# A change to a kernel

A Trainium2 kernel in raw Bass. Each change is traced through the code before it is run; then its result is given, and at the end why.

## The inputs

From the reference program:

~~~python
kernel_name = 'mk_adaln_d2_jaxref_r8_752c05'
~~~

The reference program's inputs, by name, type and shape:

~~~text
L0_attn_x: float32 [8, 512, 128]
L0_attn_in_proj_w: float32 [772, 128]
L0_attn_conv_w: float32 [512, 4]
L0_attn_conv_b: float32 [512]
L0_attn_dt_bias: float32 [4]
L0_attn_A_log: float32 [4]
L0_attn_D: float32 [4]
L0_attn_norm_w: float32 [256]
L0_attn_out_proj_w: float32 [128, 256]
L0_ffn_gate_w: float32 [8, 128]
L0_ffn_W1: float32 [8, 128, 128]
L0_ffn_b1: float32 [8, 128]
L0_ffn_W2: float32 [8, 128, 128]
L0_ffn_b2: float32 [8, 128]
L0_c: float32 [8, 128]
L0_wmod: float32 [128, 768]
L1_attn_Wq: float32 [128, 128]
L1_attn_bq: float32 [128]
L1_attn_Wk: float32 [128, 128]
L1_attn_bk: float32 [128]
L1_attn_Wv: float32 [128, 128]
L1_attn_bv: float32 [128]
L1_attn_Wo: float32 [128, 128]
L1_attn_bo: float32 [128]
L1_ffn_Wr: float32 [8, 128]
L1_ffn_br: float32 [8]
L1_ffn_W1: float32 [8, 512, 128]
L1_ffn_b1: float32 [8, 512]
L1_ffn_W2: float32 [8, 128, 512]
L1_ffn_b2: float32 [8, 128]
L1_ffn_gamma: float32 [128]
L1_ffn_beta: float32 [128]
L1_c: float32 [8, 128]
L1_wmod: float32 [128, 768]
~~~

## The kernel

This version passes the check below. Parts that the changes do not touch are left out, as marked.

~~~python
from contextlib import ExitStack
import concourse.bass as bass
from concourse import mybir
P = 128
F32 = mybir.dt.float32
F32R = mybir.dt.float32r
I32 = mybir.dt.int32
U32 = mybir.dt.uint32
ALU = mybir.AluOpType
ACT = mybir.ActivationFunctionType
AX = mybir.AxisListType
NB = 8
SEQ = 512
NC = SEQ // P
NT = NB * NC
D = 128
DI = 256
NH = 4
HD = DI // NH
NTAP = 4
NE = 8
FF = 512
NG = FF // P
EPS = 1e-5
CAP = int(1.25 * NB * SEQ / NE)
NTOK = NB * SEQ
REGION = NTOK + P
TILES = 2 * NTOK // P + NE
ROW = D + 4
class Chip:
    def __init__(self, nc, a, ctx):
        self.nc, self.a, self.ctx = nc, a, ctx
        self.bank = [ctx.enter_context(nc.psum_tensor(f"bank{i}", [P, 512], F32)) for i in range(8)]
        self.S = {}
        self.base = {}
        self.retired = []
        sb = lambda name, shape, dt=F32: ctx.enter_context(nc.sbuf_tensor(name, shape, dt))
        self.x = sb("x", [P, NT, D])
        self.h_all = sb("h_all", [P, NB, SEQ])
        self.ident = sb("ident", [P, P])
        self.ones = sb("ones", [P, P])
        self.half_neg = sb("half_neg", [P, NC])
        self.eps = sb("eps", [P, NC])
# ... lines 44 to 46 left out
        self.gate_rows = sb("gate_rows", [P, 3, NB, D])
        self.lg = sb("lg", [P, NT, NE])
# ... lines 49 to 55 stand in the diff
        self.attn_b = sb("attn_b", [P, 2])
        self.bv = sb("bv", [P, D])
        self.bo = sb("bo", [P, D])
        self.wr = sb("wr", [P, NE])
# ... lines 60 to 73 stand in the diff
        for n in counting_on:
            old, stands_at = self.retired.pop(0) if self.retired else (None, 0)
            self.S[n] = self.S[old] if old else self.ctx.enter_context(self.nc.semaphore(n))
            self.base[n] = stands_at
    def wait(self, e, name, n):
        if not isinstance(n, int) or n > 0:
            e.wait_ge(self.S[name], n + self.base[name] if name in self.base else n)
    def alone(self, e, s):
        if not isinstance(s, int):
            e.nop(nofuse=True)
def bc3(ap, n, m):
    return ap.rearrange("p (h o) -> p h o", o=1).broadcast_to([P, n, m])
def conditioning(nc, k, a, ctx, spare):
    x, ident, ones, mod, rows0, gate_rows = k.x, k.ident, k.ones, k.mod, k.rows0, k.gate_rows
    bank, S = k.bank, k.S
    k.sems(("c_in", "x_in", "aw_in", "c_tanh", "c_dve", "c_mm", "c_mod", "c_gate", "c_row_mm", "c_ev_a", "c_ev_d", "c_set"))
    sb = lambda name, shape, dt=F32: ctx.enter_context(nc.sbuf_tensor(name, shape, dt))
# ... lines 91 to 98 left out
    def start_sp(sp):
        for dst, key in ((cT[:], "cT"), (wmod, "wmod"), (pick, "pick"), (ident[:], "ident")):
            sp.dma_start(dst, a[key]).then_inc(S["c_in"], 16)
        sp.dma_start(x[:], a["x"].rearrange("b (c p) d -> p (b c) d", p=P)).then_inc(S["x_in"], 16)
        for dst, key in ((k.attn_w, "attn_w"), (k.attn_b, "attn_b"), (k.bv, "bv"), (k.bo, "bo"), (k.wr, "wr"), (k.br, "br"), (k.iota, "iota")):
# ... lines 104 to 109 left out
    def start_act(act):
        ac = nc.scalar
# ... lines 112 to 117 left out
        for b in range(NB):
            act.wait_ge(S["c_row_mm"], 2 * b + 2)
            src = bank[2 + 2 * (b % 3)]
# ... lines 121 to 126 left out
        def step(ins):
            n[0] += 1
            ins.then_inc(S["c_dve"], 1)
            dve.wait_ge(S["c_dve"], n[0])
# ... lines 131 to 133 left out
        step(v.scalar_tensor_tensor(out=cu[:], in0=cu[:], scalar=1.0, in1=cT[:], op0=ALU.add, op1=ALU.mult))
# ... lines 135 to 140 left out
        step(v.scalar_tensor_tensor(out=gates, in0=sign, scalar=1.0, in1=size, op0=ALU.subtract, op1=ALU.mult))
# ... lines 142 to 153 left out
        t_ = nc.tensor
# ... lines 155 to 174 left out
def mixer(nc, chip, a):
    x, h_all, ident, mod, ones, lg, ix, rows0, bank, S = (
        chip.x, chip.h_all, chip.ident, chip.mod, chip.ones, chip.lg, chip.ix, chip.rows0, chip.bank, chip.S)
    half_neg, eps, wait, alone = chip.half_neg[:, 0:1], chip.eps[:, 0:1], chip.wait, chip.alone
    with ExitStack() as ctx:
        def sb(name, shape, dt=F32):
            return ctx.enter_context(nc.sbuf_tensor(name, shape, dt))
# ... lines 182 to 226 left out
        yz = sb("yz", [P, 2, DI]); ysq = sb("ysq", [P, DI]); ss = sb("ss", [P, 2, 1]); sse = sb("sse", [P, 2, 1]); rr = sb("rr", [P, 2, 1])
        yt = sb("yt", [P, 2, DI])
# ... lines 229 to 235 stand in the diff
            "d_abs", "d_exp", "d_ln", "d_dt", "d_dta", "d_da", "d_tr", "d_tz", "d_scan", "d_tr2", "d_cum", "d_mm", "d_tot",
            "s_xc", "s_tr", "s_g", "s_bc", "s_xb", "s_lt", "s_mt", "s_xdt", "s_xdw", "s_xd",
# ... lines 238 to 242 left out
        FIRST, LAST = -9, NT + 3
        def slots(e, body):
# ... lines 245 to 256 left out
        def bc3(ap, n, m):
            return ap.rearrange("p (h o) -> p h o", o=1).broadcast_to([P, n, m])
        @block.sync
        def _(sp):
            start_sp(sp)
            for dst, key in ((wstage[:, 0, :], "w_xbc"), (cwb, "conv_w"), (wz[:], "w_zdt"), (conv_b[:], "conv_b"), (dt_b[:], "dt_b"),
                             (a_log[:], "a_log"), (d_bc[:], "d_bc"), (norm_w[:], "norm_w"), (wo[:], "w_out"),
                             (gw[:], "gate_w"), (ident4[:], "ident4"), (sel[:], "sel"), (sel127[:], "sel127")):
# ... lines 265 to 270 stand in the diff
            g = nc.gpsimd
            n = [0]
            def step(ins):
                n[0] += 1
                ins.then_inc(S["set_pool"], 1)
                pool.wait_ge(S["set_pool"], n[0])
# ... lines 277 to 280 left out
            pool.wait_ge(S["w_in"], 16 * 13)
# ... lines 282 to 294 left out
            def body(s, b, c, has):
# ... lines 296 to 442 left out
            def step(ins):
                n[0] += 1
                ins.then_inc(S["set_dve"], 1)
                dve.wait_ge(S["set_dve"], n[0])
# ... lines 447 to 698 left out
    chip.retired = [(n, NT) for n in (
        "ln1_stats", "ln1_mv", "ln1_ve", "ln1_rs", "ln1_xn", "res_1", "res_2", "h_staged", "f_mm", "f_t", "z_mm", "z_act", "z_dt", "z_s",
        "s_xc", "s_tr", "s_g", "s_bc", "s_xb", "s_lt", "s_mt", "s_xdt", "s_xdw", "s_xd", "s_ymm", "s_smm", "s_sd", "s_y3", "s_yz",
        "s_ss", "s_sse", "s_rr", "t_y", "t_h2", "o_mm", "o_x", "ln2_stats", "ln2_mv", "ln2_ve", "ln2_rs", "ln2_xn",
        "r_mm", "r_lg", "r_mx", "r_mi")]
def l0_experts(nc, k, a):
    x, h_all, ones, lg, ix, bank, S = k.x, k.h_all, k.ones, k.lg, k.ix, k.bank, k.S
    wait, alone = k.wait, k.alone
    k.sems(("g_step", "g_cnt", "g_flag", "g_in", "g_sh", "g_exp", "g_comb", "g_hmm", "g_hev", "g_ymm", "g_acc", "g_gated", "g_x"))
    with ExitStack() as ctx:
        sb = lambda name, shape, dt=F32: ctx.enter_context(nc.sbuf_tensor(name, shape, dt))
# ... lines 710 to 712 left out
        w1 = sb("g_w1", [P, NE, D]); w2 = sb("g_w2", [P, NE, D]); b1 = sb("g_b1", [P, NE]); b2 = sb("g_b2", [1, NE, D])
        ht = sb("g_ht", [P, 2, SEQ]); acc = sb("g_acc_sb", [P, 2, NC, D]); gated = sb("g_gated_sb", [P, NC, D])
# ... lines 715 to 722 left out
            def step(ins):
                n[0] += 1
                ins.then_inc(S["g_step"], 1)
                dve.wait_ge(S["g_step"], n[0])
# ... lines 727 to 801 left out
        def _(pe):
# ... lines 803 to 805 left out
            with pe.If(any_expert_kept(pe)):
                pe.wait_ge(S["g_in"], 64)
                def hidden(b, e):
                    wait(pe, "g_hev", b * NE + e)
                    t_.matmul(bank[e % 2][:], w1[:, e, :], h_all[:, b, :], start=True, stop=True).then_inc(S["g_hmm"], 1)
                def sequence(b):
                    hidden(b, 0)
                    for e in range(NE):
                        wait(pe, "g_hev", b * NE + e + 1)
                        wait(pe, "g_acc", (b * NE + e) * NC)
                        for c in range(NC):
                            y = bank[4 + e % 2][:, c * P:c * P + P]
                            t_.matmul(y, ht[:, e % 2, c * P:c * P + P], w2[:, e, :], start=True, stop=False)
                            mm = t_.matmul(y, ones[0:1, :], b2[:, e, :], start=False, stop=True)
# ... lines 820 to 825 left out
def attention(nc, k, a):
    x, h_all, ident, mod, lg, bank, S = k.x, k.h_all, k.ident, k.mod, k.lg, k.bank, k.S
    wait, alone = k.wait, k.alone
# ... lines 829 to 833 left out
    with ExitStack() as ctx:
        sb = lambda name, shape, dt=F32: ctx.enter_context(nc.sbuf_tensor(name, shape, dt))
# ... lines 836 to 847 left out
        ediff = sb("ediff", [P, NC]); mk = sb("mk", [P, 2, NC, NE]); ms = sb("ms", [P, NC, NE]); rk = sb("rk", [P, NC, NE]); base = sb("base", [P, NC + 1, NE])
        mr = sb("mr", [P, 2, NC, NE]); posf = sb("posf", [P, 2, NC]); pos = sb("pos", [P, 2, NC], I32); wa = sb("wa", [P, NC])
        row = sb("row", [P, NC, 2, ROW]); scaled = sb("scaled", [P, NC, D])
        dest = sb("dest", [P, NT, 2], I32); tri = sb("tri", [P, P])
        h4_rows = h_all[:].rearrange("p b (c d) -> p (b c) d", c=NC)
        wq, wk, wv, wo = (k.attn_w[:, i, :] for i in range(4))
        block = ctx.enter_context(nc.Block())
        def run(e, body):
# ... lines 856 to 858 left out
            body(2, True, True, True, True)
            with e.Fori(3, NB - 1) as s:
                body(s, True, True, True, True)
            body(NB - 1, False, True, True, True)
            body(NB, False, False, True, True)
            body(NB + 1, False, False, False, True)
        def rows(s):
            return bass.ds(s * NC, NC)
        @block.sync
        def _(sp):
# ... lines 869 to 880 stand in the diff
            g.memset(row[:], 0.0)
            g.tensor_scalar(bq[:], k.attn_b[:, 0:1], 0.125, None, ALU.mult).then_inc(S["a_set"], 1)
            pool.wait_ge(S["a_set"], 1)
            def body(s, A, B, C, Q):
                if A:
                    wait(pool, "a_mv", NC * (s + 2))
                    g.tensor_tensor(ve_a[:], mv_a[:].rearrange("p c t -> p (c t)")[:, 1::2], k.eps[:], ALU.add).then_inc(S["a_ve"], 1)
                    wait(pool, "a_ve", s + 2)
                    g.tensor_tensor(rs_a[:], ve_a[:], k.half_neg[:], ALU.pow).then_inc(S["a_rs"], 1)
                if B:
                    wait(pool, "bo_x", s)
                    alone(pool, s)
                    g.tensor_tensor(bog[:], k.bo[:], k.gate_rows[:, 1, s, :], ALU.mult).then_inc(S["bog"], 1)
                    wait(pool, "bog", s + 1)
                    wait(pool, "a_xn", NC * (s + 1))
                    alone(pool, s)
                    g.tensor_tensor(x[:, rows(s), :], x[:, rows(s), :], bog[:].rearrange("p (o d) -> p o d", o=1).broadcast_to([P, NC, D]),
                                    ALU.add).then_inc(S["bo_x"], 1)
                    wait(pool, "op_mm", s)
                    alone(pool, s)
                    g.tensor_tensor(wog[:], wo, k.gate_rows[:, 1, s, :], ALU.mult).then_inc(S["wo_g"], 1)
                if C:
                    wait(pool, "b_mv", NC * s)
                    g.tensor_tensor(ve_b[:], mv_b[:].rearrange("p c t -> p (c t)")[:, 1::2], k.eps[:], ALU.add).then_inc(S["b_ve"], 1)
                    wait(pool, "b_ve", s)
# ... lines 906 to 912 stand in the diff
                        for i in range(2):
                            pool.indirect_dma_start(k.queue, bass.IndirectOffsetOnAxis(ap=pos[:, i, c:c + 1], axis=0),
                                                    row[:, c, i, :], None).then_inc(S["q_queued"], 16)
                if C:
                    wait(pool, "b_xn", NC * s)
                    alone(pool, s)
                    g.tensor_tensor(scaled[:], xn_b[:], k.moe_rows[:, s - 1, 1, :].rearrange("p (o d) -> p o d", o=1).broadcast_to([P, NC, D]),
                                    ALU.mult).then_inc(S["b_scaled"], 1)
                    wait(pool, "b_scaled", s)
                    wait(pool, "q_queued", 16 * 2 * NC * (s - 1))
                    alone(pool, s)
                    g.tensor_tensor(row[:, :, 0, 0:D], scaled[:], k.moe_rows[:, s - 1, 0, :].rearrange("p (o d) -> p o d", o=1).broadcast_to([P, NC, D]),
                                    ALU.add).then_inc(S["b_row"], 1)
            run(pool, body)
        @block.scalar
        def _(act):
            ac = nc.scalar
            act.wait_ge(S["a_set"], 1)
            def body(s, A, B, C, Q):
                if Q:
                    wait(act, "q_diff", s - 1)
                    ac.activation(ediff[:], ediff[:], ACT.Exp).then_inc(S["q_exp"], 1)
                if C:
                    wait(act, "ot_mm", s)
                    ac.activation(oT[:], bank[0][:], ACT.Copy).then_inc(S["ot_ev"], 1)
                if B:
                    wait(act, "q_mm", s + 1)
                    ac.activation(qT[:], bank[1][:], ACT.Identity, scale=0.125, bias=bq[:]).then_inc(S["q_ev"], 1)
                    wait(act, "k_mm", s + 1)
                    ac.activation(kT[:], bank[2][:], ACT.Identity, bias=k.attn_b[:, 1:2]).then_inc(S["k_ev"], 1)
                if Q:
                    wait(act, "b_row", s - 1)
                    alone(act, s)
                    ac.activation(row[:, :, 1, 0:D], row[:, :, 0, 0:D], ACT.Copy)
                    ac.activation(h4_rows[:, rows(s - 2), :], row[:, :, 0, 0:D], ACT.Copy).then_inc(S["b_rows"], 1)
                for c in range(NC):
                    if B:
                        wait(act, "sc_max", NC * s + c + 1)
                        ac.activation(pr[:, c, :], bank[5 + c % 2][:], ACT.Exp, bias=nmx[:, c:c + 1], accum_out=sm[:, c:c + 1]).then_inc(S["sc_exp"], 1)
                    if A and c == 1:
                        wait(act, "a_t", s + 2)
                        alone(act, s)
                        ac.activation(h3[:], bank[0][:], ACT.Identity, scale=mod[:, 1, 1, bass.ds(s + 1, 1)],
                                      bias=mod[:, 1, 0, bass.ds(s + 1, 1)]).then_inc(S["a_h"], 1)
                if C:
                    wait(act, "b_t", s)
                    alone(act, s)
                    ac.activation(h4[:], bank[1][:], ACT.Identity, scale=mod[:, 1, 4, bass.ds(s - 1, 1)],
                                  bias=mod[:, 1, 3, bass.ds(s - 1, 1)]).then_inc(S["b_h"], 1)
            run(act, body)
        @block.vector
        def _(dve):
# ... lines 965 to 968 left out
            def body(s, A, B, C, Q):
# ... lines 970 to 981 left out
                if C:
# ... lines 983 to 995 left out
                    for c in range(NC):
                        v.bn_aggr(mv_b[:, c, :], st_b[:, c, :]).then_inc(S["b_mv"], 1)
                for c in range(NC):
# ... lines 999 to 1002 left out
                    if A and c == 1:
                        wait(dve, "a_rs", s + 2)
                        wait(dve, "a_t", s + 1)
                        for c2 in range(NC):
                            v.tensor_scalar(xn_a[:, c2, :], x[:, (s + 1) * NC + c2, :], mv_a[:, c2, 0:1], rs_a[:, c2:c2 + 1],
                                            ALU.subtract, ALU.mult).then_inc(S["a_xn"], 1)
                    if C and c == 1:
                        wait(dve, "b_rs", s)
                        wait(dve, "b_t", s - 1)
                        for c2 in range(NC):
                            v.tensor_scalar(xn_b[:, c2, :], x[:, (s - 1) * NC + c2, :], mv_b[:, c2, 0:1], rs_b[:, c2:c2 + 1],
                                            ALU.subtract, ALU.mult).then_inc(S["b_xn"], 1)
                if B:
# ... lines 1016 to 1018 left out
                    wait(dve, "op_x", NC * s)
# ... lines 1020 to 1026 stand in the diff
                        wait(dve, "q_step", n[0])
                    wait(dve, "q_rank", s - 1)
# ... lines 1029 to 1032 left out
                    step(v.tensor_tensor(mr[:].rearrange("p i c e -> p i (c e)"), mk[:].rearrange("p i c e -> p i (c e)"),
                                         rk[:].rearrange("p (o c) e -> p o (c e)", o=1).broadcast_to([P, 2, NC * NE]), ALU.mult))
                    step(v.tensor_reduce(posf[:], mr[:], AX.X, ALU.add))
                    wait(dve, "q_queued", 16 * 2 * NC * (s - 2))
                    v.tensor_copy(pos[:], posf[:]).then_inc(S["q_pos"], 1)
                    v.tensor_copy(row[:, :, :, D:D + 1].bitcast(I32), dest[:, rows(s - 2), :].rearrange("p c (i o) -> p c i o", o=1)).then_inc(S["q_dest"], 1)
# ... lines 1039 to 1047 stand in the diff
                    v.tensor_tensor(lg4[:], bank[2][:, 0:NC * NE].rearrange("p (c e) -> p c e", c=NC),
                                    k.br[:].rearrange("p (o e) -> p o e", o=1).broadcast_to([P, NC, NE]), ALU.add).then_inc(S["b_lg"], 1)
# ... lines 1050 to 1057 left out
                    v.tensor_tensor(ediff[:].rearrange("p (c o) -> p c o", o=1), top[:, :, 1:2], top[:, :, 0:1], ALU.subtract).then_inc(S["q_diff"], 1)
# ... lines 1059 to 1062 left out
                    for i in range(2):
                        v.tensor_tensor(mk[:, i], topf[:, :, i:i + 1].broadcast_to([P, NC, NE]),
                                        k.iota[:].rearrange("p (o e) -> p o e", o=1).broadcast_to([P, NC, NE]), ALU.is_equal).then_inc(S["q_mask"], 1)
# ... lines 1066 to 1068 left out
            v.tensor_copy(k.filled[:], base[:, 0, :]).then_inc(S["q_filled"], 1)
            dve.wait_ge(S["q_filled"], 1)
        @block.tensor
        def _(pe):
            t_ = nc.tensor
            pe.wait_ge(S["l_in"], 48)
            def body(s, A, B, C, Q):
                if C:
                    wait(pe, "p_ev", NC * s)
                    wait(pe, "a_h", s + 1 if A or B else NB)
                    for i in range(NC):
                        mm = t_.matmul(bank[0][:], vv[:, i, :], pt[:, i, :], start=(i == 0), stop=(i == NC - 1))
                    mm.then_inc(S["ot_mm"], 1)
                if B:
                    wait(pe, "a_h", s + 1)
# ... lines 1084 to 1090 stand in the diff
                        mm = t_.matmul(bank[3][:, c * P:c * P + P], h3[:, c * P:c * P + P], wv, start=True, stop=True)
                    mm.then_inc(S["v_mm"], 1)
                if C:
# ... lines 1094 to 1096 left out
                    for c in range(NC):
                        mm = t_.matmul(bank[4][:, c * P:c * P + P], oT[:, c * P:c * P + P], wog[:], start=True, stop=True)
                    mm.then_inc(S["op_mm"], 1)
# ... lines 1100 to 1105 left out
                if A:
# ... lines 1107 to 1109 left out
                    for c in range(NC):
                        mm = t_.transpose(bank[0][:, c * P:c * P + P], xn_a[:, c, :], ident[:])
                    mm.then_inc(S["a_t"], 1)
# ... lines 1113 to 1118 left out
                if B:
                    for c in range(NC):
# ... lines 1121 to 1124 left out
                        for i in range(NC):
                            mm = t_.transpose(bank[7 if c % 2 == 0 else 3][:, i * P:i * P + P], pr[:, c, i * P:i * P + P], ident[:])
                        mm.then_inc(S["p_t"], 1)
                if C:
                    wait(pe, "b_xn", NC * s)
                    wait(pe, "q_ev", s + 1 if B else NB)
                    for c in range(NC):
                        mm = t_.transpose(bank[1][:, c * P:c * P + P], xn_b[:, c, :], ident[:])
                    mm.then_inc(S["b_t"], 1)
# ... lines 1134 to 1274 stand in the diff
            n = [0]
            def step(ins):
                n[0] += 1
# ... lines 1278 to 1285 stand in the diff
            step(v.tensor_reduce(tiles[:], over[:], AX.X, ALU.add))
            step(v.tensor_tensor_scan(ends[:], k.ones[:, 0:NE], tiles[:], 0.0, ALU.mult, ALU.add))
            step(v.tensor_scalar(skip[:], tiles[:], -float(P), float(REGION), ALU.mult, ALU.add))
            step(v.tensor_scalar(ends[:], ends[:], float(P), None, ALU.mult))
            step(v.tensor_tensor(past[:], bc3(tile_rows[:], TILES, NE), row(ends[:], TILES), ALU.is_ge))
            step(v.tensor_reduce(tile_f[:], past[:], AX.X, ALU.add))
            step(v.tensor_scalar(tile_f[:], tile_f[:], float(NE - 1), None, ALU.min))
            step(v.tensor_copy(tile_e[:], tile_f[:]))
            step(v.tensor_tensor(past[:], past[:], row(skip[:], TILES), ALU.mult))
            step(v.tensor_reduce(tile_r[:], past[:], AX.X, ALU.add))
# ... lines 1296 to 1383 stand in the diff
        mixer(nc, k, a)
# ... lines 1385 to 1389 left out
def _layouts(i):
# ... lines 1391 to 1406 left out
    return {
# ... lines 1408 to 1420 left out
        "ident": eye, "ident4": f(np.tile(eye, (1, NC))), "sel": f(sel.reshape(16, 16 * P)), "sel127": sel127,
# ... lines 1422 to 1435 left out
        "tile_rows": rep(np.arange(TILES, dtype=np.float32) * P),
# ... lines 1437 to 1453 left out
~~~

## The check

Each version is built for the chip and then run in the instruction-level simulator with its race detector on. The run must end, and the outputs must be finite and agree with the reference within bounds. A version can fail by a data race, a semaphore race, a deadlock, NaN or inf, wrong values, a read of memory that it has not written, or a refusal by the build. The simulator fills memory that was never written with NaN and refuses most reads of bytes that still belong to an earlier tile. The race detector takes semaphore waits and drains, with what follows from them, as order. Queue order serves between TensorE's matmuls and transposes, except in the row-tile case below; on another engine it does not order a compute instruction's write after an earlier compute instruction's read, whatever the distance. It also counts as data races, when nothing orders them, two engines on one PSUM bank and 32-partition quadrant, reads included; two matmuls from different row tiles of one tiling mode into one bank and quadrant; and two Pool instructions in which different Q7 cores both read or both write the same 16 partitions, the cores being counted from each operand's start partition. A wait on an engine's compute instruction covers its earlier compute instructions. Most reads of SBUF or PSUM bytes last written under another tensor's name are refused, padding included.

## Change 1, to the kernel above

~~~diff
--- before.py
+++ after.py
@@ -49,7 +49,6 @@
         self.ix = sb("ix", [P, NT, 2])
         self.iota = sb("iota", [P, NE])
         self.filled = sb("filled", [P, NE])
-        self.top_w = sb("top_w", [P, 2, NT])
         self.queue = nc.dram_tensor("queue", (NE * REGION + NE * P, ROW), F32).ap()
         self.results = nc.dram_tensor("results", (2 * NTOK + 2 * NE * P, D), F32).ap()
         self.attn_w = sb("attn_w", [P, 4, D])
@@ -60,14 +59,12 @@
         self.br = sb("br", [P, NE])
     def expert_weights(self, ctx):
         sb = lambda name, shape: ctx.enter_context(self.nc.sbuf_tensor(name, shape, F32))
-        self.w1 = sb("w1", [P, NE, FF])
+        self.w1 = sb("w1", [P, NE, FF + NG])
         self.w2 = sb("w2", [P, NE, NG, D])
-        self.b1 = sb("b1", [P, NE, FF])
         self.b2 = sb("b2", [P, NE, D])
         self.gamma, self.beta = sb("gamma", [P, D]), sb("beta", [P, D])
         self.gg, self.gb = sb("gg", [P, NB, D]), sb("gb", [P, NB, D])
-        self.starts, self.tile_rows, self.pad_at = sb("starts", [P, NE]), sb("tile_rows", [P, TILES]), sb("pad_at", [P, 1])
-        self.pad_rows = sb("pad_rows", [P, 2 * NE, ROW])
+        self.starts, self.tile_rows = sb("starts", [P, NE]), sb("tile_rows", [P, TILES])
     def sems(self, names, counting_on=()):
         for n in names:
             self.S[n] = self.ctx.enter_context(self.nc.semaphore(n))
@@ -229,7 +226,7 @@
         hc = sb("hc", [P, 2, P])
         lgc = sb("lgc", [P, 2, NE]); mx = sb("mx", [P, 2, NE]); mi = sb("mi", [P, 2, NE], U32)
         chip.sems((
-            "w_in", "set_pool", "set_dve", "set_act",
+            "w_in", "pad_in", "set_pool", "set_dve", "set_act",
             "pe_slot", "act_slot", "dve_slot", "pool_slot",
             "ln1_stats", "ln1_mv", "ln1_ve", "ln1_rs", "ln1_xn", "res_1", "res_2", "h_staged", "h_split", "h_split_hi",
             "f_mm", "f_v", "f_t", "z_mm", "z_act", "z_dt", "z_s",
@@ -265,6 +262,11 @@
                 sp.dma_start(dst, a[key]).then_inc(S["w_in"], 16)
             sp.wait_ge(S["w_in"], 16 * 13)
             sp.wait_ge(S["aw_in"], 16 * 7)
+            for e in range(NE):
+                sp.dma_start(chip.queue[e * REGION:(e + 1) * REGION, :].rearrange("(r p) w -> p r w", p=P),
+                             a["pad_rows"][:, e, :].rearrange("p (o w) -> p o w", o=1).broadcast_to([P, REGION // P, ROW])).then_inc(S["pad_in"], 16)
+            sp.dma_start(chip.queue[NE * REGION:, :].rearrange("(e p) r -> p e r", p=P), a["pad_rows"][:, NE:, :]).then_inc(S["pad_in"], 16)
+            sp.wait_ge(S["pad_in"], 16 * (NE + 1))
         @block.gpsimd
         def _(pool):
             start_pool(pool)
@@ -869,12 +871,12 @@
             for dst, key in ((dest[:], "dest"), (tri[:], "tri"), (k.filled[:], "queue_starts")):
                 sp.dma_start(dst, a[key]).then_inc(S["l_in"], 16)
             sp.wait_ge(S["l_in"], 48)
-            for dst, key in ((k.gamma, "gamma"), (k.beta, "beta"), (k.pad_rows, "pad_rows"), (k.starts, "queue_starts"), (k.tile_rows, "tile_rows"), (k.pad_at, "pad_at"),
-                             (k.w1, "w1"), (k.b1, "b1"), (k.w2, "w2"), (k.b2, "b2")):
-                sp.dma_start(dst[:], a[key]).then_inc(S["l_in"], 16)
-            sp.wait_ge(S["l_in"], 16 * 13)
-            sp.dma_start(k.queue[NE * REGION:, :].rearrange("(e p) r -> p e r", p=P), k.pad_rows[:, NE:, :]).then_inc(S["l_in"], 16)
-            sp.wait_ge(S["l_in"], 16 * 14)
+            for dst, src in ((k.gamma[:], a["gamma"]), (k.beta[:], a["beta"]), (k.starts[:], a["queue_starts"]), (k.tile_rows[:], a["tile_rows"]),
+                             (k.w1[:, :, 0:FF], a["w1"]), (k.w2[:], a["w2"]), (k.b2[:], a["b2"])):
+                sp.dma_start(dst, src).then_inc(S["l_in"], 16)
+            for e in range(NE):
+                sp.dma_start(k.w1[:, e, FF:], a["b1"][0, e].rearrange("(g p) -> p g", p=P), allow_slow_non_contiguous=True).then_inc(S["l_in"], 16)
+            sp.wait_ge(S["l_in"], 16 * 18)
         @block.gpsimd
         def _(pool):
             g = nc.gpsimd
@@ -906,7 +908,7 @@
                     g.tensor_tensor(rs_b[:], ve_b[:], k.half_neg[:], ALU.pow).then_inc(S["b_rs"], 1)
                 if Q:
                     wait(pool, "q_pos", s - 1)
-                    wait(pool, "q_dest", s - 1)
+                    wait(pool, "q_dest", 2 * (s - 1))
                     wait(pool, "b_rows", s - 1)
                     alone(pool, s)
                     for c in range(NC):
@@ -1020,7 +1022,7 @@
                     alone(dve, s)
                     v.reciprocal(rinv[:], sm[:]).then_inc(S["p_rinv"], 1)
                 if Q:
-                    n = [9 * (s - 2)]
+                    n = [8 * (s - 2)]
                     def step(ins):
                         n[0] = n[0] + 1
                         ins.then_inc(S["q_step"], 1)
@@ -1039,9 +1041,10 @@
                     wait(dve, "q_exp", s - 1)
                     v.tensor_scalar(wa[:], ediff[:], 1.0, None, ALU.add).then_inc(S["q_best"], 1)
                     wait(dve, "q_best", 2 * (s - 2) + 1)
-                    v.reciprocal(k.top_w[:, 0, rows(s - 2)], wa[:]).then_inc(S["q_best"], 1)
+                    v.reciprocal(row[:, :, 0, D + 1], wa[:]).then_inc(S["q_best"], 1)
                     wait(dve, "q_best", 2 * (s - 2) + 2)
-                    step(v.tensor_tensor(k.top_w[:, 1, rows(s - 2)], k.top_w[:, 0, rows(s - 2)], ediff[:], ALU.mult))
+                    v.tensor_tensor(row[:, :, 1, D + 1], row[:, :, 0, D + 1], ediff[:], ALU.mult).then_inc(S["q_dest"], 1)
+                    wait(dve, "q_dest", 2 * (s - 1))
                 if C:
                     wait(dve, "b_lg_mm", s)
                     alone(dve, s)
@@ -1084,7 +1087,7 @@
                     wait(pe, "b_h", s - 1)
                     t_.matmul(bank[1][:], wq, h3[:], start=True, stop=True).then_inc(S["q_mm"], 1)
                     wait(pe, "b_lg", s - 1)
-                    wait(pe, "q_step", 9 * (s - 2))
+                    wait(pe, "q_step", 8 * (s - 2))
                     t_.matmul(bank[2][:], wk, h3[:], start=True, stop=True).then_inc(S["k_mm"], 1)
                     wait(pe, "p_ev", NC * s)
                     for c in range(NC):
@@ -1134,141 +1137,116 @@
                     wait(pe, "b_h", s)
                     wait(pe, "k_ev", s + 1 if B else NB)
                     if Q:
-                        wait(pe, "q_step", 9 * (s - 2) + 6)
+                        wait(pe, "q_step", 8 * (s - 2) + 6)
                     for c in range(NC):
                         mm = t_.matmul(bank[2][:, c * NE:c * NE + NE], h4[:, c * P:c * P + P], k.wr[:], start=True, stop=True)
                     mm.then_inc(S["b_lg_mm"], 1)
             run(pe, body)
 def l1_experts(nc, k, a, out):
-    x, ident, bank, S, filled, w1, w2, b1, b2 = k.x, k.ident, k.bank, k.S, k.filled, k.w1, k.w2, k.b1, k.b2
-    wait, alone = k.wait, k.alone
+    x, ident, bank, S, filled, w1, w2, b2 = k.x, k.ident, k.bank, k.S, k.filled, k.w1, k.w2, k.b2
+    wait = k.wait
     UN = 8
-    k.sems(("e_step", "e_tab", "e_pad", "e_pads", "e_out")
-           + tuple(f"tile_in{i}" for i in range(UN)) + tuple(f"y_out{i}" for i in range(UN)) + ("y_in0", "y_in1"),
-           counting_on=("x_t", "x_ev", "h_mm", "h_ev", "ht_mm", "ht_ev", "y_mm", "y_ev",
-            "s_1", "s_2", "f_stats", "f_mv", "f_ve", "f_rs", "f_n", "f_x", "f_gg", "f_g", "f_x2"))
+    USED = 2 * NTOK // P + NE - 1
+    k.sems(("e_step", "e_tab", "e_out")
+           + tuple(f"tile_in{i}" for i in range(UN)) + tuple(f"y_out{i}" for i in range(UN)) + tuple(f"y_in{b}" for b in range(NB)),
+           counting_on=("x_t", "x_ev", "w_cp", "h_mm", "ht_a", "ht_d", "y_mm", "y_ev", "y_sc",
+            "t_sum", "f_stats", "f_mv", "f_ve", "f_rs", "f_nm", "f_n", "f_x", "f_gg", "f_g", "f_x2"))
     h4_rows = k.h_all[:].rearrange("p b (c d) -> p (b c) d", c=NC)
     with ExitStack() as ctx:
         sb = lambda name, shape, dt=F32: ctx.enter_context(nc.sbuf_tensor(name, shape, dt))
-        starts, tile_rows, pad_at, pad_rows, gg, gb = k.starts, k.tile_rows, k.pad_at, k.pad_rows, k.gg, k.gb
+        starts, tile_rows, gg, gb = k.starts, k.tile_rows, k.gg, k.gb
         count = sb("count", [P, NE]); over = sb("over", [P, NE, NT]); tiles = sb("tiles", [P, NE]); ends = sb("ends", [P, NE])
         skip = sb("skip", [P, NE]); past = sb("past", [P, TILES, NE]); tile_f = sb("tile_f", [P, TILES]); tile_e = sb("tile_e", [P, TILES], I32)
         tile_r = sb("tile_r", [P, TILES]); tile_at = sb("tile_at", [P, TILES], I32)
-        padf = sb("padf", [P, NE]); padi = sb("padi", [P, NE], I32)
-        xg = sb("xg", [P, UN, ROW]); xt = sb("xt", [P, 2, P]); hs = sb("hs", [P, 2, FF]); ht = sb("ht", [P, 2, FF]); ys = sb("ys", [P, UN, D])
-        yy = sb("yy", [P, 2, 2, NC, D]); acc = sb("acc", [P, NC, D]); tgt = sb("tgt", [P, 2, NC, D])
-        st = sb("st_f", [P, NC, 6]); mv = sb("mv_f", [P, 2, NC, 2]); ve = sb("ve_f", [P, NC]); rs = sb("rs_f", [P, 2, NC])
-        nn = sb("nn", [P, NC, D]); ng = sb("ng", [P, NC, D])
+        xg = sb("xg", [P, UN, ROW]); xt = sb("xt", [P, 2, P]); wc = sb("wc", [P, 2, FF + NG]); ht = sb("ht", [P, 2, FF])
+        ys = sb("ys", [P, UN, D]); yw = sb("yw", [P, UN, D])
+        yy = sb("yy", [P, NB, 2, NC, D])
+        st = sb("st_f", [P, 2, NC, 6]); mv = sb("mv_f", [P, 2, NC, 2]); ve = sb("ve_f", [P, 2, NC]); rs = sb("rs_f", [P, 2, NC]); nm = sb("nm_f", [P, 2, NC])
+        nn = sb("nn", [P, 2, NC, D]); ng = sb("ng", [P, 2, NC, D])
         block = ctx.enter_context(nc.Block())
-        def rounds(e, body):
-            for s in range(-2, UN):
-                body(s, s % UN, s // UN, lambda lag: 0 <= s - lag < TILES)
-            with e.Fori(1, TILES // UN - 1) as i:
-                for c in range(UN):
-                    body(i * UN + c, c, i, lambda lag: True)
-            for s in range(TILES - UN, TILES + 1):
-                body(s, s % UN, s // UN, lambda lag: 0 <= s - lag < TILES)
         def expert(e, t):
-            at = tile_e[0:1, t:t + 1] if isinstance(t, int) else tile_e[0:1, bass.ds(t, 1)]
-            return e.value_load(at, min_val=0, max_val=NE - 1)
+            return e.value_load(tile_e[0:1, t:t + 1], min_val=0, max_val=NE - 1)
         @block.sync
         def _(sp):
             sp.wait_ge(S["e_tab"], 1)
             sp.wait_ge(S["q_queued"], 16 * 2 * NT)
-            sp.wait_ge(S["e_pads"], 16 * NE)
-            def load(t, c, rnd):
-                wait(sp, f"y_out{c}", 16 * rnd)
-                at = tile_at[0:1, t:t + 1] if isinstance(t, int) else tile_at[0:1, bass.ds(t, 1)]
-                r = sp.value_load(at, min_val=0, max_val=(NE * REGION + NE * P) - P)
+            for t in range(USED):
+                c = t % UN
+                wait(sp, f"y_out{c}", 16 * (t // UN))
+                r = sp.value_load(tile_at[0:1, t:t + 1], min_val=0, max_val=(NE * REGION + NE * P) - P)
                 sp.dma_start(xg[:, c, :], k.queue[bass.ds(r, P), :]).then_inc(S[f"tile_in{c}"], 16)
             for c in range(UN):
-                load(c, c, 0)
-            with sp.Fori(1, TILES // UN) as i:
-                for c in range(UN):
-                    load(i * UN + c, c, i)
-            for c in range(UN):
-                sp.wait_ge(S[f"y_out{c}"], 16 * (TILES // UN))
+                sp.wait_ge(S[f"y_out{c}"], 16 * len(range(c, USED, UN)))
             rv = k.results[0:2 * NTOK, :].rearrange("(i t p) d -> p i t d", i=2, p=P)
             ov = out.rearrange("b (c p) d -> p (b c) d", p=P)
-            def bring(b, par, rnd):
-                wait(sp, "s_2", NC * (b - 1))
+            for b in range(NB):
                 for i in range(2):
-                    sp.dma_start(yy[:, par, i], rv[:, i, bass.ds(b * NC, NC), :]).then_inc(S[f"y_in{par}"], 16)
-            def send(b):
+                    sp.dma_start(yy[:, b, i], rv[:, i, b * NC:(b + 1) * NC, :]).then_inc(S[f"y_in{b}"], 16)
+            for b in range(NB):
                 wait(sp, "f_x2", b + 1)
-                sp.dma_start(ov[:, bass.ds(b * NC, NC), :], x[:, bass.ds(b * NC, NC), :]).then_inc(S["e_out"], 16)
-            bring(0, 0, 0)
-            bring(1, 1, 0)
-            with sp.Fori(1, NB // 2) as i:
-                for par in range(2):
-                    bring(2 * i + par, par, i)
-                    send(2 * i + par - 2)
-            send(NB - 2)
-            send(NB - 1)
+                sp.dma_start(ov[:, b * NC:(b + 1) * NC, :], x[:, b * NC:(b + 1) * NC, :]).then_inc(S["e_out"], 16)
             sp.wait_ge(S["e_out"], 16 * NB)
         @block.gpsimd
         def _(pool):
             g = nc.gpsimd
-            pool.wait_ge(S["e_pad"], 1)
-            for e in range(NE):
-                pool.indirect_dma_start(k.queue, bass.IndirectOffsetOnAxis(ap=padi[:, e:e + 1], axis=0), pad_rows[:, e, :], None).then_inc(S["e_pads"], 16)
-            def tile(s, c, i, has):
-                if has(1):
-                    cc = (c - 1) % UN
-                    wait(pool, "y_ev", s)
-                    alone(pool, s)
-                    pool.indirect_dma_start(k.results, bass.IndirectOffsetOnAxis(ap=xg[:, cc, D:D + 1].bitcast(I32), axis=0),
-                                            ys[:, cc, :], None).then_inc(S[f"y_out{cc}"], 16)
-                if c == 1 and (not isinstance(s, int) or 0 <= i < NB):
+            for t in range(USED):
+                c = t % UN
+                wait(pool, "y_sc", t + 1)
+                pool.indirect_dma_start(k.results, bass.IndirectOffsetOnAxis(ap=xg[:, c, D:D + 1].bitcast(I32), axis=0),
+                                        yw[:, c, :], None).then_inc(S[f"y_out{c}"], 16)
+                if t % UN == 1 and t // UN < NB:
+                    i = t // UN
                     g.tensor_tensor(gg[:, i, :], k.gamma[:], k.gate_rows[:, 2, i, :], ALU.mult)
                     g.tensor_tensor(gb[:, i, :], k.beta[:], k.gate_rows[:, 2, i, :], ALU.mult).then_inc(S["f_gg"], 1)
-                if c == UN // 2 and (not isinstance(s, int) or 0 <= i < NB):
+                if t % UN == UN // 2 and t // UN < NB:
+                    i = t // UN
                     wait(pool, "f_gg", i + 1)
-                    alone(pool, s)
-                    g.tensor_tensor(x[:, bass.ds(i * NC, NC), :], x[:, bass.ds(i * NC, NC), :],
+                    g.tensor_tensor(x[:, i * NC:(i + 1) * NC, :], x[:, i * NC:(i + 1) * NC, :],
                                     gb[:, i, :].rearrange("p (o d) -> p o d", o=1).broadcast_to([P, NC, D]), ALU.add).then_inc(S["f_x"], 1)
-            rounds(pool, tile)
-            pool.wait_ge(S["f_x"], NB)
-            def scale(i, par):
-                b = 2 * i + par
+            for b in range(NB):
+                q = b % 2
                 wait(pool, "f_mv", NC * (b + 1))
-                wait(pool, "f_rs", b)
-                wait(pool, "f_n", b - 1)
-                g.tensor_tensor(ve[:], mv[:, par].rearrange("p c t -> p (c t)")[:, 1::2], k.eps[:], ALU.add).then_inc(S["f_ve"], 1)
+                wait(pool, "f_nm", b - 1)
+                g.tensor_tensor(ve[:, q, :], mv[:, q].rearrange("p c t -> p (c t)")[:, 1::2], k.eps[:], ALU.add).then_inc(S["f_ve"], 1)
                 wait(pool, "f_ve", b + 1)
-                g.tensor_tensor(rs[:, par, :], ve[:], k.half_neg[:], ALU.pow).then_inc(S["f_rs"], 1)
-            def join(i, par):
-                b = 2 * i + par
-                wait(pool, "f_n", b + 1)
-                wait(pool, "f_x2", b)
-                alone(pool, i)
-                g.tensor_tensor(ng[:], nn[:], gg[:, b, :].rearrange("p (o d) -> p o d", o=1).broadcast_to([P, NC, D]), ALU.mult).then_inc(S["f_g"], 1)
-                wait(pool, "f_g", b + 1)
-                alone(pool, i)
-                g.tensor_tensor(x[:, bass.ds(b * NC, NC), :], x[:, bass.ds(b * NC, NC), :], ng[:], ALU.add).then_inc(S["f_x2"], 1)
-            scale(0, 0)
-            scale(0, 1)
-            join(0, 0)
-            with pool.Fori(1, NB // 2) as i:
-                scale(i, 0)
-                join(i - 1, 1)
-                scale(i, 1)
-                join(i, 0)
-            join(NB // 2 - 1, 1)
+                wait(pool, "f_n", NC * (b - 1))
+                g.tensor_tensor(rs[:, q, :], ve[:, q, :], k.half_neg[:], ALU.pow).then_inc(S["f_rs"], 1)
         @block.scalar
         def _(act):
             ac = nc.scalar
-            def tile(s, c, i, has):
-                p = c % 2
-                if has(-2):
-                    wait(act, "x_t", s + 3)
-                    wait(act, "h_mm", s + 1)
-                    ac.activation(xt[:, p, :], bank[p][:, 0:P], ACT.Copy).then_inc(S["x_ev"], 1)
-                if has(0):
-                    wait(act, "ht_mm", s + 1)
-                    wait(act, "y_mm", s - 1)
-                    ac.activation(ht[:, p, :], bank[4 + p][:], ACT.Relu).then_inc(S["ht_ev"], 1)
-            rounds(act, tile)
+            def turn(t):
+                wait(act, "x_t", t + 1)
+                wait(act, "h_mm", 2 * (t - 1))
+                ac.activation(xt[:, t % 2, :], bank[t % 2][:, 0:P], ACT.Copy).then_inc(S["x_ev"], 1)
+            def weigh(t):
+                c = t % UN
+                wait(act, "y_ev", t + 1)
+                wait(act, f"y_out{c}", 16 * (t // UN))
+                ac.activation(yw[:, c, :], ys[:, c, :], ACT.Copy, scale=xg[:, c, D + 1:D + 2]).then_inc(S["y_sc"], 1)
+            turn(0)
+            turn(1)
+            for t in range(-1, USED):
+                p = (t + 1) % 2
+                if t + 2 < USED and t >= 0:
+                    turn(t + 2)
+                if t >= 1:
+                    weigh(t - 1)
+                if t + 1 < USED:
+                    wait(act, "y_mm", t)
+                    wait(act, "w_cp", t + 2)
+                    wait(act, "h_mm", 2 * (t + 1) + 1)
+                    for g in range(NG // 2):
+                        ac.activation(ht[:, p, g * P:g * P + P], bank[2 + p][:, g * P:g * P + P], ACT.Relu,
+                                      bias=wc[:, p, FF + g:FF + g + 1]).then_inc(S["ht_a"], 1)
+            weigh(USED - 1)
+            for b in range(NB):
+                q = b % 2
+                wait(act, "f_nm", b + 1)
+                wait(act, "t_sum", b + 1)
+                wait(act, "f_g", b - 1)
+                for c in range(NC):
+                    ac.activation(nn[:, q, c, :], bank[b % 4][:, c * P:c * P + P], ACT.Identity,
+                                  scale=rs[:, q, c:c + 1], bias=nm[:, q, c:c + 1]).then_inc(S["f_n"], 1)
         @block.vector
         def _(dve):
             v = nc.vector
@@ -1278,8 +1256,6 @@
                 ins.then_inc(S["e_step"], 1)
                 dve.wait_ge(S["e_step"], n[0])
             row = lambda ap, m: ap.rearrange("p (o e) -> p o e", o=1).broadcast_to([P, m, NE])
-            step(v.tensor_scalar(padf[:], filled[:], pad_at[:], None, ALU.add))
-            v.tensor_copy(padi[:], padf[:]).then_inc(S["e_pad"], 1)
             step(v.tensor_tensor(count[:], filled[:], starts[:], ALU.subtract))
             step(v.tensor_tensor(over[:], bc3(count[:], NE, NT),
                                  tile_rows[:, 0:NT].rearrange("p (o t) -> p o t", o=1).broadcast_to([P, NE, NT]), ALU.is_gt))
@@ -1296,88 +1272,107 @@
             step(v.tensor_tensor(tile_r[:], tile_r[:], tile_rows[:], ALU.add))
             v.tensor_copy(tile_at[:], tile_r[:]).then_inc(S["e_tab"], 1)
             dve.wait_ge(S["e_tab"], 1)
-            def tile(s, c, i, has):
-                p = c % 2
-                if has(-1):
-                    e = expert(dve, s + 1)
-                    wait(dve, "h_mm", s + 2)
-                    wait(dve, "ht_mm", s)
-                    v.tensor_tensor(hs[:, 1 - p, :], bank[3 - p][:], b1[:, e, :], ALU.add).then_inc(S["h_ev"], 1)
-                if has(1):
-                    e = expert(dve, s - 1)
-                    wait(dve, "y_mm", s)
-                    cc = (c - 1) % UN
-                    wait(dve, f"y_out{cc}", 16 * (i if c else i - 1))
-                    alone(dve, s)
-                    v.tensor_tensor(ys[:, cc, :], bank[7 - p][:, 0:D], b2[:, e, :], ALU.add).then_inc(S["y_ev"], 1)
-            rounds(dve, tile)
-            def gather(i, par):
-                b = 2 * i + par
-                wait(dve, f"y_in{par}", 32 * (i + 1))
-                wait(dve, "s_2", NC * b)
+            def bring(t):
+                p = t % 2
+                e = expert(dve, t)
+                wait(dve, "h_mm", 2 * (t - 1))
+                wait(dve, "ht_a", (NG // 2) * (t - 1))
+                wait(dve, "ht_d", (NG // 2) * (t - 1))
+                v.tensor_copy(wc[:, p, :], w1[:, e, :]).then_inc(S["w_cp"], 1)
+            bring(0)
+            bring(1)
+            for t in range(-1, USED):
+                p = (t + 1) % 2
+                if t >= 0 and t + 2 < USED:
+                    bring(t + 2)
+                if t + 1 < USED:
+                    wait(dve, "y_mm", t)
+                    wait(dve, "w_cp", t + 2)
+                    wait(dve, "h_mm", 2 * (t + 2))
+                    for g in range(NG // 2, NG):
+                        v.tensor_scalar(ht[:, p, g * P:g * P + P], bank[6 + p][:, g * P:g * P + P], wc[:, p, FF + g:FF + g + 1], 0.0,
+                                        ALU.add, ALU.max).then_inc(S["ht_d"], 1)
+                if t >= 0:
+                    c = t % UN
+                    e = expert(dve, t)
+                    wait(dve, "y_mm", t + 1)
+                    wait(dve, "y_sc", t - UN + 1)
+                    v.tensor_tensor(ys[:, c, :], bank[4 + t % 2][:, 0:D], b2[:, e, :], ALU.add).then_inc(S["y_ev"], 1)
+            def stats(b):
+                q = b % 2
+                wait(dve, "t_sum", b + 1)
+                wait(dve, "f_rs", b - 1)
                 for c in range(NC):
-                    v.scalar_tensor_tensor(out=acc[:, c, :], in0=yy[:, par, 0, c, :], scalar=k.top_w[:, 0, bass.ds(b * NC + c, 1)],
-                                           in1=h4_rows[:, b * NC + c, :], op0=ALU.mult, op1=ALU.add).then_inc(S["s_1"], 1)
-                wait(dve, "s_1", NC * (b + 1))
-                wait(dve, "f_n", b - 1)
+                    v.bn_stats(st[:, q, c, :], bank[b % 4][:, c * P:c * P + P]).then_inc(S["f_stats"], 1)
+                wait(dve, "f_stats", NC * (b + 1))
                 for c in range(NC):
-                    v.scalar_tensor_tensor(out=tgt[:, par, c, :], in0=yy[:, par, 1, c, :], scalar=k.top_w[:, 1, bass.ds(b * NC + c, 1)],
-                                           in1=acc[:, c, :], op0=ALU.mult, op1=ALU.add).then_inc(S["s_2"], 1)
-                wait(dve, "s_2", NC * (b + 1))
-                wait(dve, "f_mv", NC * b)
-                alone(dve, i)
-                for c in range(NC):
-                    v.bn_stats(st[:, c, :], tgt[:, par, c, :]).then_inc(S["f_stats"], 1)
-                wait(dve, "f_stats", NC * (b + 1))
-                alone(dve, i)
-                for c in range(NC):
-                    v.bn_aggr(mv[:, par, c, :], st[:, c, :]).then_inc(S["f_mv"], 1)
-            def norm(i, par):
-                b = 2 * i + par
+                    v.bn_aggr(mv[:, q, c, :], st[:, q, c, :]).then_inc(S["f_mv"], 1)
+            def shift(b):
+                q = b % 2
                 wait(dve, "f_rs", b + 1)
-                wait(dve, "f_g", b)
-                for c in range(NC):
-                    ins = v.tensor_scalar(nn[:, c, :], tgt[:, par, c, :], mv[:, par, c, 0:1], rs[:, par, c:c + 1], ALU.subtract, ALU.mult)
-                ins.then_inc(S["f_n"], 1)
-            gather(0, 0)
-            gather(0, 1)
-            norm(0, 0)
-            with dve.Fori(1, NB // 2) as i:
-                gather(i, 0)
-                norm(i - 1, 1)
-                gather(i, 1)
-                norm(i, 0)
-            norm(NB // 2 - 1, 1)
+                wait(dve, "f_mv", NC * (b + 1))
+                wait(dve, "f_n", NC * (b - 1))
+                v.scalar_tensor_tensor(out=nm[:, q, :], in0=mv[:, q].rearrange("p c t -> p (c t)")[:, 0::2], scalar=-1.0, in1=rs[:, q, :],
+                                       op0=ALU.mult, op1=ALU.mult).then_inc(S["f_nm"], 1)
+            def join(b):
+                q = b % 2
+                wait(dve, "f_n", NC * (b + 1))
+                wait(dve, "f_gg", NB)
+                v.tensor_tensor(ng[:, q], nn[:, q], gg[:, b, :].rearrange("p (o d) -> p o d", o=1).broadcast_to([P, NC, D]), ALU.mult).then_inc(S["f_g"], 1)
+                wait(dve, "f_g", b + 1)
+                wait(dve, "f_x", NB)
+                v.tensor_tensor(x[:, b * NC:(b + 1) * NC, :], x[:, b * NC:(b + 1) * NC, :], ng[:, q], ALU.add).then_inc(S["f_x2"], 1)
+            stats(0)
+            for b in range(NB):
+                if b + 1 < NB:
+                    stats(b + 1)
+                shift(b)
+                if b >= 1:
+                    join(b - 1)
+            join(NB - 1)
         @block.tensor
         def _(pe):
             t_ = nc.tensor
             pe.wait_ge(S["e_tab"], 1)
-            def tile(s, c, i, has):
-                p = c % 2
-                if has(-2):
-                    c2 = (c + 2) % UN
-                    wait(pe, f"tile_in{c2}", 16 * (i + 1 if c < UN - 2 else i + 2))
-                    wait(pe, "x_ev", s + 1)
-                    t_.transpose(bank[p][:, 0:P], xg[:, c2, 0:D], ident[:]).then_inc(S["x_t"], 1)
-                if has(-1):
-                    e = expert(pe, s + 1)
-                    wait(pe, "x_ev", s + 2)
-                    wait(pe, "h_ev", s)
-                    t_.matmul(bank[3 - p][:], xt[:, 1 - p, :], w1[:, e, :], start=True, stop=True).then_inc(S["h_mm"], 1)
-                if has(0):
-                    wait(pe, "h_ev", s + 1)
-                    wait(pe, "ht_ev", s - 1)
-                    for g in range(NG):
-                        mm = t_.transpose(bank[4 + p][:, g * P:g * P + P], hs[:, p, g * P:g * P + P], ident[:])
-                    mm.then_inc(S["ht_mm"], 1)
-                if has(1):
-                    e = expert(pe, s - 1)
-                    wait(pe, "ht_ev", s)
-                    wait(pe, "y_ev", s - 2)
-                    for g in range(NG):
-                        mm = t_.matmul(bank[7 - p][:, 0:D], ht[:, 1 - p, g * P:g * P + P], w2[:, e, g, :], start=(g == 0), stop=(g == NG - 1))
-                    mm.then_inc(S["y_mm"], 1)
-            rounds(pe, tile)
+            def turn(t):
+                c = t % UN
+                wait(pe, f"tile_in{c}", 16 * (t // UN + 1))
+                wait(pe, "x_ev", t - 1)
+                t_.transpose(bank[t % 2][:, 0:P], xg[:, c, 0:D], ident[:]).then_inc(S["x_t"], 1)
+            def hidden(t):
+                p = t % 2
+                wait(pe, "x_ev", t + 1)
+                wait(pe, "w_cp", t + 1)
+                wait(pe, "ht_a", (NG // 2) * (t - 1))
+                wait(pe, "ht_d", (NG // 2) * (t - 1))
+                for g in range(NG):
+                    mm = t_.matmul(bank[(2 if g < NG // 2 else 6) + p][:, g * P:g * P + P], wc[:, p, g * P:g * P + P], xt[:, p, :], start=True, stop=True)
+                    if g % 2:
+                        mm.then_inc(S["h_mm"], 1)
+            turn(0)
+            turn(1)
+            hidden(0)
+            for t in range(USED):
+                p = t % 2
+                if t + 2 < USED:
+                    turn(t + 2)
+                if t + 1 < USED:
+                    hidden(t + 1)
+                e = expert(pe, t)
+                wait(pe, "ht_a", (NG // 2) * (t + 1))
+                wait(pe, "ht_d", (NG // 2) * (t + 1))
+                wait(pe, "y_ev", t - 1)
+                for g in range(NG):
+                    mm = t_.matmul(bank[4 + p][:, 0:D], ht[:, p, g * P:g * P + P], w2[:, e, g, :], start=(g == 0), stop=(g == NG - 1))
+                mm.then_inc(S["y_mm"], 1)
+            for b in range(NB):
+                pe.wait_ge(S[f"y_in{b}"], 32)
+                wait(pe, "f_n", NC * (b - 3))
+                wait(pe, "f_mv", NC * (b - 3))
+                whole = lambda ap: ap.rearrange("p c d -> p (c d)")
+                t_.matmul(bank[b % 4][:], ident[:], whole(h4_rows[:, b * NC:(b + 1) * NC, :]), start=True, stop=False)
+                t_.matmul(bank[b % 4][:], ident[:], whole(yy[:, b, 0]), start=False, stop=False)
+                t_.matmul(bank[b % 4][:], ident[:], whole(yy[:, b, 1]), start=False, stop=True).then_inc(S["t_sum"], 1)
 def build_program(nc, a, out):
     with ExitStack() as ctx:
         k = Chip(nc, a, ctx)
~~~

### Trace

1. The hunks in order.
- `Chip`: `top_w` goes. `w1` becomes [P, 8, 516]; `b1`, `pad_at` and `pad_rows` leave SBUF.
- Mixer: semaphore `pad_in`; nine DMAs fill `queue` on `sync`.
- Attention `sync`: 3 + 7 + 8 DMAs on `l_in`; b1 lands in `w1[:, e, FF:]`.
- Attention Pool and Vector: `q_dest` counts two per pass; weights go into column D+1 of `row`; `q_step` goes from 9 to 8 per pass.
- Attention TensorE: waits at 8*(s-2) and +6.
- `l1_experts`: 71 unrolled tiles; `wc`, `yw`, eight `yy` slots; banks 0/1 transpose, 2/3 and 6/7 hidden, 4/5 output, 0-3 final sum; LayerNorm split over three engines.

2. Space. The weights shrink by 16384 (`b1`) + 8448 (`pad_rows`) + 256 (`top_w`) bytes. In `l1_experts`, `yy` grows by 24576, `wc` adds 4128, `yw` 4096, and `nn`/`ng` 4096; `hs` (4096), `acc` (2048) and `tgt` (4096) go. The net is under 2.5 KiB. The printed large tensors of that phase sum to roughly 160 KiB against the 208 KiB the Trainium skill's SBUF page gives as usable.

3. Queue fill. REGION = 4224 = 33*128, so each destination view is [128, 33, 132], and the source repeats `pad_rows[:, e, :]` with step 0. A source may repeat; each destination element is named once. `sp.wait_ge(S["pad_in"], 16 * (NE + 1))` = 144 covers all nine before the mixer's block ends, so the attention scatters come later. Can pad rows collide in `results`? Tiles start on multiples of 128, so the pads of an expert's last tile have distinct p. Tiles per expert are the ceiling of count/128, so only that tile shows pads. The contents of `pad_rows` are left out; it already served as pad rows.

4. Is USED = 71 enough? Counts sum to 8192, and the sum of ceilings is at most floor((8192 + 8*127)/128) = 71. Unused tiles map to NE*REGION + 128*(t - total), at most seven in, all filled by the ninth DMA. Closed.

5. `l_in`: 3 + 7 + 8 = 18, matching `16 * 18`. `a["b1"][0, e]` viewed "(g p) -> p g" puts b1[e, g*128+p] at partition p, column FF+g. Destination [P, 4] matches.

6. Attention weights. Vector waits `q_queued` for 16*2*NC*(s-2), so the earlier scatter has read `row`; at s = 2 that is 0, with no scatter before it. It then copies dest (`q_dest` 1), reciprocal writes `row[:, :, 0, D + 1]`, `q_best` 2 is awaited, and the product raises `q_dest` to 2. Pool waits for 2*(s-1) = 2. At s = 9 both are 16. Later writes of `ediff` follow the trailing `q_dest` wait. The removed step was the last of nine, so +6 keeps its meaning. Could Pool now deadlock? Its new need is `q_exp`, ScalarE's first item in the pass, which needs only the previous pass's `q_diff`. No cycle.

7. Tile loop, Tensor side. `hidden(0)` fills bank 2 (g 0,1) and 6 (g 2,3), with `h_mm` 1 then 2. ScalarE's tile u waits 2u+1 and reads bank 2+p; Vector waits 2(u+1) and reads bank 6+p. `hidden(u)` waits `ht_a` and `ht_d` 2(u-1), so tile u-2 is drained from both banks. Output y(t) waits `ht_a`, `ht_d` 2(t+1) and `y_ev` t-1, freeing bank 4+p. Orientation: `wc` chunk [D, 128] with `xt` [D, tokens] gives [ff, tokens], so a per-partition bias fits, and `ht` chunks serve as the stationary operand directly.

8. Buffers. `bring(u)` waits `h_mm`, `ht_a`, `ht_d` 2(u-1): all three readers of `wc[p]` from u-2. `turn(t)` on ScalarE waits `h_mm` 2(t-1) for `xt`; on TensorE it waits `x_ev` t-1 for the bank. `ht` writers wait `y_mm` u-1. `ys` waits `y_sc` t-7, `yw` waits `y_out` 16*(t//8). `xg` slot c is reloaded after `y_out`, which follows `y_sc`, hence the scale read too. The scale is an SBUF pointer operand, which the skill's ScalarE page allows.

9. Deadlock by hand. TensorE at t=0: turn(2) needs `x_ev` 1, hidden(1) needs `x_ev` 2 and `w_cp` 2, y(0) needs `ht_a` 2, `ht_d` 2; all come from the prologues and trip -1. At t=30, hidden(31) needs `w_cp` 32 (bring(31), Vector trip 29) and `x_ev` 32 (ScalarE trip 29). y(30) needs ScalarE's tile 30 in trip 29, after weigh(28), after `y_ev` 29, after y(28). At t=70 no turn or hidden remains; weigh(69), then weigh(70). `y_out` ends at 9*16 for c 0-6 and 8*16 for c 7, as `len(range(c, USED, UN))` gives.

10. Final sum. Banks 0-3 are free: TensorE has waited `x_ev` 71 and `ht_a` 142. Each `yy[:, b]` has its own semaphore, waited at 32. The three identity matmuls form one group with a single start, 512 columns. Do ScalarE and Vector read one bank together? ScalarE waits `f_nm` b+1, raised after stats(b) and stats(b+1); meanwhile stats(b+2) is in another bank. TensorE at b+4 waits `f_n` and `f_mv` NC*(b+1). Closed.

11. LayerNorm reuse. `bn_aggr` for b=2 overwrites `mv[:, 0]`, read by shift(0) on the same engine with no direct wait. The wait on `f_stats` 12 covers earlier Vector instructions, shift(0) among them. `rs` waits `f_n` NC*(b-1) and `f_nm` b-1; `nm` waits `f_n`; `nn` waits `f_g` b-1. `ng` at b=2 after the add of join(0): `f_n` 12 implies `f_nm` 3, issued after join(0). join waits `f_x` NB and `f_gg` NB. Order check: join(1) needs `f_n` 8, ScalarE's b=1 needs `f_g` 0 and `f_nm` 2. No cycle.

12. Semaphores. `counting_on` asks for 20 names, served from the 45 retired names less what attention took (left out); with none left a fresh one is made with base 0. All 20 are awaited through `wait`, which adds the base; `y_in` and `e_tab` are fresh and awaited raw. Growth is at most six.

13. Registers: Vector now makes 142 unrolled `value_load` calls against about 48 before. The builder's handling is not printed and the Trainium skill does not say; it remains the open risk.

14. Weighing: no unordered access or wrong count was found. The riskiest new access is the `mv`/`ng` reuse on Vector, closed by `wait(dve, "f_stats", NC * (b + 1))` and by `wait(dve, "f_n", NC * (b + 1))`. The forecast is a pass, with a build refusal the main alternative.

Verdict before the run: it passes the check (chance of passing: 80 in 100).

### Result

The version passed the check. It also gave the right result on a Trainium2 chip.

## Why change 1 passed

A near version failed with a data race:

~~~text
PsumBankConflict: PSUM bank conflict (core 0): Activation READ(bank2) and the earlier PE WRITE(bank2) both use PSUM bank 2, partitions 0-31, and nothing orders them: the earlier instruction is PE instruction #1591 and engine Activation is only synchronized with PE instructions through #1589.
Prior Instruction I-12948 :  PE Matmult out=[dt.float32@bank2_set+384:[[512, 128], [1, 128]]] in=[dt.float32@xt_set:[[256, 128], [1, 128]], dt.float32@wc_set+384:[[1032, 128], [1, 128]]] start_tensor_calc=True stop_tensor_calc=True tile_size=(128, 128) tile_position=(0, 0)  update:S[h_mm]++1
[cut]
~~~

From that version to this one:

~~~diff
--- before.py
+++ after.py
@@ -1291,5 +1291,5 @@
                     wait(dve, "h_mm", 2 * (t + 2))
                     for g in range(NG // 2, NG):
-                        v.tensor_scalar(ht[:, p, g * P:g * P + P], bank[2 + p][:, g * P:g * P + P], wc[:, p, FF + g:FF + g + 1], 0.0,
+                        v.tensor_scalar(ht[:, p, g * P:g * P + P], bank[6 + p][:, g * P:g * P + P], wc[:, p, FF + g:FF + g + 1], 0.0,
                                         ALU.add, ALU.max).then_inc(S["ht_d"], 1)
                 if t >= 0:
@@ -1347,5 +1347,5 @@
                 wait(pe, "ht_d", (NG // 2) * (t - 1))
                 for g in range(NG):
-                    mm = t_.matmul(bank[2 + p][:, g * P:g * P + P], wc[:, p, g * P:g * P + P], xt[:, p, :], start=True, stop=True)
+                    mm = t_.matmul(bank[(2 if g < NG // 2 else 6) + p][:, g * P:g * P + P], wc[:, p, g * P:g * P + P], xt[:, p, :], start=True, stop=True)
                     if g % 2:
                         mm.then_inc(S["h_mm"], 1)
~~~

The place that could break most easily is the hidden layer's output. `hidden(t)` issues four matmuls and raises `h_mm` after g=1 and g=3. ScalarE starts on the first half, at `2 * (t + 1) + 1` for tile t+1, while TensorE may still be writing the second.

The line that keeps this right is `bank[(2 if g < NG // 2 else 6) + p]`, matched by Vector's read of `bank[6 + p]`. ScalarE's half has its own bank, complete at its wait. Vector's half is read after `2 * (t + 2)`, when all four matmuls are done.

The near version put all four in `bank[2 + p]`. Its message shows this pair: the write at `bank2_set+384` with `wc_set+384` is g=3, PE #1591, and Activation is synchronized only through #1589, which by the spacing is g=1. The columns are disjoint, yet the bank and partitions are shared. The rule, in the check's text and on the Trainium skill's PSUM page, goes by bank and 32-partition quadrant, not by address.

ScalarE and Vector reading that one bank together would break the same rule; the message does not name that pair.

The kernel before the change was protected by one full-width matmul, one `h_mm` per tile and Vector as sole reader.

The trace in hindsight. Step 7 decided it: it placed g 0,1 in bank 2 and g 2,3 in bank 6, and matched ScalarE's 2u+1 and Vector's 2(u+1) to them. Recounted: 71 tiles, 18 DMAs on `l_in`, 20 names in `counting_on` against 45 retired (how many of those attention took first is left out), 142 value loads against 48, and six more semaphores at most.

Step 14 ranked the `mv`/`ng` reuse as riskiest and did not return to the split banks, where the near version failed. Step 13's open doubt about unrolled `value_load` calls is settled by the build. Step 3 rested on left-out `pad_rows` contents, step 6 on left-out `q_step` lines, and step 2 on the printed tensors only.

To carry over. When a reader is released after part of a group of matmuls, check that the matmuls still to come write another PSUM bank or quadrant than the one it reads, or that TensorE first waits for the reader; disjoint columns in one bank and quadrant still conflict when nothing orders them.
